# A change to a kernel

A Trainium2 kernel in Tile for eight cores. Each change is traced through the code before it is run; then its result is given, and at the end why.

## The inputs

From the reference program:

~~~python
kernel_name = 'mk_flamingo_gated_d2_seqx_r8_4fc3f5'
~~~

The reference program's inputs, by name, type and shape, before any split over the cores:

~~~text
x: bfloat16 [16, 128, 128]
ctx_1024: bfloat16 [16, 120, 128]
g_xattn: bfloat16 [2]
g_ffn: bfloat16 [2]
L0_xattn_Wq: bfloat16 [128, 128]
L0_xattn_bq: bfloat16 [128]
L0_xattn_Wk: bfloat16 [128, 128]
L0_xattn_bk: bfloat16 [128]
L0_xattn_Wv: bfloat16 [128, 128]
L0_xattn_bv: bfloat16 [128]
L0_xattn_Wo: bfloat16 [128, 128]
L0_xattn_bo: bfloat16 [128]
L0_ffn_norm_scale: bfloat16 [128]
L0_ffn_wg: bfloat16 [128, 16]
L0_ffn_bg: bfloat16 [16]
L0_ffn_w1: bfloat16 [16, 128, 256]
L0_ffn_b1: bfloat16 [16, 256]
L0_ffn_w2: bfloat16 [16, 128, 128]
L0_ffn_b2: bfloat16 [16, 128]
L1_xattn_Wq: bfloat16 [128, 128]
L1_xattn_bq: bfloat16 [128]
L1_xattn_Wk: bfloat16 [128, 128]
L1_xattn_bk: bfloat16 [128]
L1_xattn_Wv: bfloat16 [128, 128]
L1_xattn_bv: bfloat16 [128]
L1_ffn_W_exp: bfloat16 [128, 512]
L1_ffn_b_exp: bfloat16 [512]
L1_ffn_up_weights: bfloat16 [9, 256, 2, 2]
L1_ffn_up_bias: bfloat16 [512]
L1_ffn_down_weights: bfloat16 [9, 256, 2, 2]
L1_ffn_W_con: bfloat16 [512, 128]
L1_ffn_b_con: bfloat16 [128]
L1_ffn_down_bias: bfloat16 [128]
~~~

## The kernel

This version passes the check below. Parts that the changes do not touch are left out, as marked.

~~~python
import math
import numpy as np
import ml_dtypes
import concourse.bass as bass
from concourse import mybir
ACTF = mybir.ActivationFunctionType
ALU = mybir.AluOpType
AX = mybir.AxisListType
F32 = mybir.dt.float32
BF16 = mybir.dt.bfloat16
CORES = ("core_a", "core_b", "hbm")
S, M, D, E = 128, 120, 128, 16
EPS = 1e-5
BIG = 3.0e38
def input_shard_spec():
    return {"x": (CORES, None, None), "ctx_1024": (CORES, None, None)}
C_ID = 0
C_MASK = 128
C_EROW = 132
C_N = 136
# ... lines 21 to 41 left out
def kernel(tc, ins, outs):
# ... lines 43 to 52 left out
    ):
        def prep(shape=(128, 512), dt=F32, tag="prep"):
            return ps.tile(list(shape), dt, name=tag, bufs=2 if tag in ("big0", "big1") else 1)
        def small(b, shape=(128, 512), dt=F32):
            return ps.tile(list(shape), dt, name=f"small{b}", bufs=1)
        def big(b, shape=(128, 512)):
            return ps.tile(list(shape), F32, name=f"big{b}", bufs=2)
        def sb(b, shape, dt, name, bufs=1):
            return a.tile(list(shape), dt, name=f"{name}_{b}", bufs=bufs)
        def tile(name, shape, dt=BF16):
            return w.tile(list(shape), dt, name=name)
        def load(t, src, eng=nc.sync):
            eng.dma_start(out=t, in_=src)
        row = lambda n: ins[n].rearrange("(r d) -> r d", d=128)
        colv = lambda n: ins[n].rearrange("(r p) -> p r", p=128)
        x_in = tile("x_in", [128, 2, 128])
        ct = tile("ct", [128, C_N])
        wk, wq, wv, wo = [tile(n, [128, 128]) for n in ("wk", "wq", "wv", "wo")]
        ctx = tile("ctx", [128, 2, 128])
        cols = tile("cols", [128, 14])
        brow = tile("brow", [1, 3, 128])
        gat = tile("gat", [128, 4])
# ... lines 75 to 79 left out
        zs = tile("zs", [64, 28, 128])
        ut = tile("ut", [64, 16 * 127])
        dt_ = tile("dt_", [64, 16 * 127])
        uv = tile("uv", [128, 2, 2, 4])
        dv = tile("dv", [128, 2, 2, 4])
        wexp = tile("wexp", [128, 512])
        wcon = tile("wcon", [128, 4, 128])
        wq1, wk1, wv1 = [tile(n, [128, 128]) for n in ("wq1", "wk1", "wv1")]
        brow2 = tile("brow2", [2, 128])
        upw = ins["L1_ffn_up_weights"].rearrange("k q a b -> k (q a b)")
        dnw = ins["L1_ffn_down_weights"].rearrange("k q a b -> k (q a b)")
        uoff = [16 * (2 ** k - 1) for k in range(7)]
        doff = [sum(2 ** (10 - q) for q in range(k)) for k in range(7)]
        w1d = ins["L0_ffn_w1"].rearrange("e h d -> h e d")
        ones = tile("ones", [128, 128])
        nc.vector.memset(ones[:], 1.0)
        hot = tile("hot", [128, 512])
        nc.gpsimd.memset(hot[:], 1.0)
        def heat(n, cols=256):
            heater = prep((128, 512), F32, "spare")
            for _ in range(n):
                nc.tensor.matmul(heater[:, 0:cols], hot[:, 0:128], hot[:, 0:cols], start=True, stop=True)
        load(x_in[:], ins["x"].rearrange("b s d -> s b d"))
        load(ct[:], cst[:, :])
        load(wk[:], ins["L0_xattn_Wk"][:, :])
        load(ctx[:M], ins["ctx_1024"].rearrange("b s d -> s b d"))
        load(wq[:], ins["L0_xattn_Wq"][:, :])
        load(cols[:, 1:2], colv("L0_xattn_bk"))
# ... lines 108 to 156 stand in the diff
            load(brow2[0:1], row("L1_ffn_b_con"))
            load(brow2[1:2], row("L1_ffn_down_bias"))
        mhalf = tile("mhalf", [128, 2], F32)
        nc.vector.memset(mhalf[:], -0.5)
        epsv = tile("epsv", [128, 2], F32)
        nc.vector.memset(epsv[:, 0:1], EPS)
        nc.vector.memset(epsv[:, 1:2], EPS * EPS / (1.0 + EPS))
        warm = tile("warm", [128, 4], F32)
        nc.scalar.activation(warm[:, 0:1], mhalf[:, 0:1], ACTF.Exp)
        negm = [tile(f"negm{b}", [128, 4, 32]) for b in range(2)]
        lpad = [tile(f"lpad{b}", [128, 20], F32) for b in range(2)]
        vaug = [tile(f"vaug{b}", [128, E, 9]) for b in range(2)]
        for b in range(2):
# ... lines 170 to 175 stand in the diff
            st = sb(b, [128, 6], F32, "st" + tag)
            mv = sb(b, [128, 2], F32, "mv" + tag)
            v = sb(b, [128, n], F32, "v" + tag)
            nc.vector.bn_stats(st[:], xt)
            nc.vector.bn_aggr(mv[:], st[:])
            nc.vector.tensor_tensor(v[:], mv[:, 1:2].broadcast_to([128, n]), epsv[:, 0:n], ALU.add)
            return mv, v
        def rpow(b, v, tag, n=1):
            r = sb(b, [128, n], F32, "r" + tag)
            nc.gpsimd.tensor_tensor(r[:], v[:], mhalf[:, 0:n], ALU.pow)
            return r
        def center(b, xt, mv, r, tag):
            xn = sb(b, [128, 128], BF16, "xn" + tag)
            nc.vector.tensor_scalar(xn[:], xt, mv[:, 0:1], r, op0=ALU.subtract, op1=ALU.mult)
            return xn
        def tsmall(b, t):
            p = small(b, (128, 128), BF16)
            transpose(p[:], t[:])
            return p
        x1, base, x2, x3 = [None] * 2, [None] * 2, [None] * 2, [None] * 2
        wT = tile("wT", [128, 4, 128])
        vec = tile("vec", [128, 3], F32)
        ctxT = tile("ctxT", [128, 2, M])
        kbd = [tile(f"kbd{b}", [128, 4, M]) for b in range(2)]
        tg = tile("tg", [128, 4], F32)
        mask = ct[:, C_MASK:C_MASK + 4].unsqueeze(2).broadcast_to([128, 4, M])
        mv, v, r1, xn1, xnT, qT = [None] * 2, [None] * 2, [None] * 2, [None] * 2, [None] * 2, [None] * 2
        for b in range(2):
            mv[b], v[b] = ln_stats(b, x_in[:, b], "1")
            r1[b] = rpow(b, v[b], "1")
        heat(6, 512)
        pw = prep((128, 128), BF16)
        transpose(pw[:], wk[:])
        nc.vector.tensor_copy(wT[:, 0], pw[:])
        for b in range(2):
            xn1[b] = center(b, x_in[:, b], mv[b], r1[b][:], "1")
        pc = prep((128, 2, 128), BF16, "big1")
        for b in range(2):
            nc.tensor.transpose(pc[:, b, 0:M], ctx[:M, b], ct[:M, C_ID:C_ID + M])
        nc.scalar.copy(ctxT[:], pc[:, :, 0:M])
        p = tsmall(0, xn1[0])
        xnT[0] = sb(0, [128, 128], BF16, "xnT")
        nc.scalar.copy(xnT[0][:], p[:])
        pw = prep((128, 128), BF16)
        transpose(pw[:], wq[:])
        nc.scalar.copy(wT[:, 1], pw[:])
        pk = prep((128, 2, M), F32, "big1")
        nc.tensor.matmul(pk[:], wT[:, 0], ctxT[:], start=True, stop=True)
        p = tsmall(1, xn1[1])
        xnT[1] = sb(1, [128, 128], BF16, "xnT")
        nc.scalar.copy(xnT[1][:], p[:])
        nc.vector.tensor_copy(vec[:, 0:2], cols[:, 0:2])
        nc.vector.scalar_tensor_tensor(kbd[0][:], pk[:, 0].unsqueeze(1).broadcast_to([128, 4, M]), vec[:, 1:2], mask,
# ... lines 229 to 237 stand in the diff
            return pq
        def query(b, pq):
            qT[b] = sb(b, [128, 128], BF16, "qT")
            nc.vector.tensor_scalar(qT[b][:], pq[:], vec[:, 0:1], 8.0 ** -0.5, op0=ALU.add, op1=ALU.mult)
        def max_mm(b, j, tag):
            rr = slice(32 * j, 32 * j + 32)
            s1 = prep((128, 4, M), F32, tag)
            nc.tensor.matmul(s1[:].rearrange("p i k -> p (i k)"), qT[b][rr], kbd[b][rr].rearrange("p i k -> p (i k)"),
                             start=True, stop=True)
            return s1
        def max_red(b, j, s1):
            nc.vector.tensor_reduce(negm[b][:, j, 0:4], s1[:], axis=AX.X, op=ALU.max, negate=True)
        nT, pT = [None] * 2, [None] * 2
        def max_t(b, eng):
            pn = tsmall(b, negm[b][:].rearrange("p j c -> p (j c)").unsqueeze(1)[:, 0])
            nT[b] = sb(b, [128, 128], BF16, "nT")
            (nc.scalar.copy if eng else nc.vector.tensor_copy)(nT[b][:], pn[:])
            pT[b] = sb(b, [128, 4, 4, 128], BF16, "pT")
        def prob_mm(b, js, tags):
            s2 = [prep((128, 512), F32, t) for t in tags]
            for i in range(4):
                for j, s in zip(js, s2):
                    rr = slice(32 * j, 32 * j + 32)
                    o = s[:M, i * 128:i * 128 + 128]
                    nc.tensor.matmul(o, kbd[b][rr, i], qT[b][rr], start=True, stop=False)
                    nc.tensor.matmul(o, ct[rr, C_EROW + i:C_EROW + i + 1].broadcast_to([32, M]), nT[b][rr],
                                     start=False, stop=True)
            return s2
        def prob_exp(b, j, s):
            nc.scalar.activation(pT[b][:M, j].rearrange("p i q -> p (i q)"), s[:M], ACTF.Exp)
        po = [None] * 2
        def pv_mm(b, hs):
            if hs[0] == 0:
                po[b] = small(b, (128, E, 9))
            for h in hs:
                nc.tensor.matmul(po[b][:, h], pT[b][:M, h // 4, h % 4], vaug[b][:M, h], start=True, stop=True)
        obs = [None] * 2
        def attn_o(b):
            rec = sb(b, [128, E], F32, "rec")
            nc.vector.reciprocal(rec[:], po[b][:, :, 8])
            ob = obs[b] = sb(b, [128, E, 8], BF16, "ob")
            nc.vector.tensor_tensor(ob[:], po[b][:, :, 0:8], rec[:].unsqueeze(2).broadcast_to([128, E, 8]), ALU.mult)
        def attn_w(b):
            pot = small(b, (128, 128), BF16)
            transpose(pot[:], obs[b][:].rearrange("p h d -> p (h d)"))
            oT = sb(b, [128, 128], BF16, "oT")
            nc.vector.tensor_copy(oT[:], pot[:])
            px = small(b, (128, 128))
            nc.tensor.matmul(px[:], oT[:], wT[:, 3], start=True, stop=True)
            return px
# ... lines 288 to 347 stand in the diff
        dgu = tile("dgu", [128, 4, 4, 128])
        dgd = tile("dgd", [128, 4, 4, 128])
        def diag_u(j, eng):
            eng.tensor_tensor(dgu[:, j], ident4,
                              cu[:, j // 2, j % 2].rearrange("p a b -> p (a b)").unsqueeze(2).broadcast_to([128, 4, 128]),
                              ALU.mult)
        def diag_d(i, eng):
# ... lines 355 to 372 stand in the diff
                src = ut[0:nn, uoff[k]:uoff[k] + 16 * lo].rearrange("n (j r w c) -> n c j w r", j=4, w=2, c=2)
# ... lines 374 to 392 stand in the diff
            v2 = sb(b, [128, 2], F32, "v2")
            r2[b] = sb(b, [128, 2], F32, "r2")
            nc.vector.bn_stats(st[:], x1[b][:])
            nc.vector.bn_aggr(mv2[b][:], st[:])
            nc.vector.tensor_tensor(v2[:], mv2[b][:, 1:2].broadcast_to([128, 2]), epsv[:], ALU.add)
            nc.gpsimd.tensor_tensor(r2[b][:, 1:2], v2[:, 1:2], mhalf[:, 0:1], ALU.pow)
            return v2
        def ln2_p(b, v2):
            nc.gpsimd.tensor_tensor(r2[b][:, 0:1], v2[:, 0:1], mhalf[:, 0:1], ALU.pow)
        def ln2_b(b):
            xn = center(b, x1[b][:], mv2[b], r2[b][:, 1:2], "2")
            return tsmall(b, xn)
        def ln2_c(b, p, eng):
            if eng:
                nc.scalar.activation(xn2T[b][:], p[:], ACTF.Copy, scale=vec[:, 2:3])
# ... lines 408 to 424 stand in the diff
            th[b] = sb(b, [128, 16], F32, "th")
            nc.scalar.activation(th[b][:], lpad[b][:, 0:16], ACTF.Tanh, bias=nmx[b][:], scale=0.5)
        def router_c(b, pg):
            nc.vector.tensor_copy(gT[b][:], pg[:])
            gscr = nc.dram_tensor(f"gscr{b}", [16, 128], BF16)
            nc.sync.dma_start(out=gscr[:, :], in_=gT[b][:])
            nc.sync.dma_start(out=gbc[b][:], in_=gscr[:, :].rearrange("(a e) t -> a e t", a=1).broadcast_to([128, 16, 128]))
        def ffn_base_a(b):
            xf = sb(b, [128, 128], F32, "xf")
            nc.gpsimd.tensor_scalar(xf[:], x1[b][:], mv2[b][:, 0:1], r2[b][:, 0:1], op0=ALU.subtract, op1=ALU.mult)
            return xf
        def ffn_base_b(b, xf):
            base[b] = tile(f"base{b}", [128, 128], F32)
            nc.vector.scalar_tensor_tensor(base[b][:], xf[:], tg[:, 2:3], x1[b][:], op0=ALU.mult, op1=ALU.add)
        py, vs = [None] * 2, [[None] * 4 for _ in range(2)]
        hs, sas, ubs = {}, {}, {}
        cycle = ["big0", "big1", "prep", "big0", "big1", "spare"]
        turn = [0]
        def bank(shape=(128, 512), dt=F32):
# ... lines 444 to 456 stand in the diff
                                 start=False, stop=(ei == 3))
        def h_all(b, q):
            h_bias(b, q)
            for c in range(2):
                h_mm(b, q, c)
        def silu(b, q):
            sas[b, q] = sb(b, [128, 512], BF16, "sa", 2)
            nc.scalar.activation(sas[b, q][:], hs[b, q][0][:], ACTF.Silu, scale=1.702)
        def lin(b, q):
            ubs[b, q] = sb(b, [128, 512], BF16, "ub", 2)
            nc.scalar.copy(ubs[b, q][:], hs[b, q][1][:])
        def glu(b, q):
            sc = sb(b, [128, 512], BF16, "sc", 2)
            nc.vector.tensor_scalar(sc[:], sas[b, q][:], kclamp, 1.0 / 1.702, op0=ALU.min, op1=ALU.mult)
            u = sb(b, [128, 512], BF16, "u", 2)
            nc.vector.tensor_scalar(u[:], ubs[b, q][:], -6.0, 8.0, op0=ALU.max, op1=ALU.min)
            vs[b][q] = sb(b, [128, 512], BF16, "v", 4)
            nc.vector.tensor_tensor(vs[b][q][:], sc[:], u[:], ALU.mult)
        def moe_y0(b):
            py[b] = small(b, (128, 128))
            nc.tensor.matmul(py[b][:], gT[b][:], b2[:], start=True, stop=False)
        ss = {}
        def moe_s(b, q, eng=nc.vector):
            ss[b, q] = sb(b, [128, 512], BF16, "s", 4)
            eng.tensor_tensor(ss[b, q][:], vs[b][q][:], gbc[b][:, 4 * q:4 * q + 4].rearrange("p e t -> p (e t)"), ALU.mult)
        def moe_y(b, q, last=False):
            for ei in range(4):
# ... lines 484 to 490 stand in the diff
            for k in ks:
                lo = 2 ** k
                t = tile(f"g{k}", [128, 4, 2, lo])
                g = fus[:, 0:8].rearrange("p (j l) -> p j l", j=4) if k == 1 else gcur[0]
                nc.gpsimd.tensor_tensor(
                    t[:], fus[:, fuo[k]:fuo[k] + 8 * lo].rearrange("p (j w l) -> p j w l", j=4, w=2),
                    g.unsqueeze(2).broadcast_to([128, 4, 2, lo]), ALU.mult)
                gcur[0] = t[:].rearrange("p j w l -> p j (w l)")
        def router_b1(b):
            dn = sb(b, [128, 16], F32, "dn")
            nc.vector.tensor_scalar(dn[:], th[b][:], -1.0, 1.0, op0=ALU.mult, op1=ALU.add)
            nu = sb(b, [128, 16], F32, "nu")
            nc.vector.scalar_tensor_tensor(nu[:], th[b][:], 1.0, sel[b][:], op0=ALU.add, op1=ALU.mult)
# ... lines 504 to 507 left out
            nc.vector.scalar_tensor_tensor(gs[:], nu[:], 1.0, rd[:], op0=ALU.mult, op1=ALU.mult, accum_out=sm[:])
# ... lines 509 to 511 left out
            nc.vector.tensor_scalar(gb[:], gs[:], rs[:], None, op0=ALU.mult)
            return gb
        def router_b2(b, gb):
# ... lines 515 to 600 stand in the diff
            nc.scalar.copy(v1[:M], pv1[:M])
        fds = tile("fds", [128, 1016])
        fdo = [sum(2 ** (9 - q) for q in range(k)) for k in range(7)]
        def sel_down():
            fd = [bank((128, 512)), bank((128, 504))]
            for k in range(7):
# ... lines 607 to 609 left out
                for rw in range(2):
                    nc.tensor.matmul(dst.rearrange("p (n c) -> p n c", c=2), zs[0:r, 14 + 2 * k + rw], src[:, rw],
                                     start=(rw == 0), stop=(rw == 1))
            nc.scalar.copy(fds[:, 0:512], fd[0][:])
            nc.scalar.copy(fds[:, 512:1016], fd[1][:])
        hcur = [fds[:, fdo[6]:fdo[6] + 8]]
        def path_down():
            for k in range(5, -1, -1):
                nn = 2 ** (8 - k)
                t = tile(f"h{k}", [128, nn, 2])
                nc.gpsimd.tensor_tensor(
                    t[:], fds[:, fdo[k]:fdo[k] + 2 * nn].rearrange("p (n c) -> p n c", c=2),
                    hcur[0].unsqueeze(2).broadcast_to([128, nn, 2]), ALU.mult)
                hcur[0] = t[:].rearrange("p n c -> p (n c)")
        def coef_down():
            d7 = dv[:, 0].rearrange("p n (w c) -> p w n c", w=2)
            d8 = dv[:, 1].rearrange("p n (w c) -> p w n c", w=2)
            for i1 in range(2):
                nc.gpsimd.tensor_tensor(cd[:, i1], d7, d8[:, i1].unsqueeze(3).broadcast_to([128, 2, 2, 2]), ALU.mult)
# ... lines 629 to 635 left out
        def fold_up_t():
            pe = bank((128, 4, 128), BF16)
            for j in range(4):
                transpose(pe[:, j], wexp[:, j * 128:j * 128 + 128])
            nc.scalar.copy(wexpT[:], pe[:])
        def fold_up_a():
            pp_ = bank((128, 4, 128))
            pgb = bank((128, 4))
            for j in range(4):
                nc.tensor.matmul(pp_[:, j], gcur[0][:, j], wexpT[:, j], start=True, stop=True)
                nc.tensor.matmul(pgb[:, j:j + 1], gcur[0][:, j], cols[:, 9 + j:10 + j], start=True, stop=True)
            nc.scalar.copy(PT[:], pp_[:])
            nc.scalar.copy(gb_[:], pgb[:])
        def fold_up_b():
            pwu = bank()
            for j in range(4):
                nc.tensor.matmul(pwu[:], PT[:, j], dgu[:, j].rearrange("p i o -> p (i o)"), start=(j == 0), stop=(j == 3))
            nc.scalar.copy(wup[:].rearrange("p j o -> p (j o)"), pwu[:])
        def fold_up_c():
            tb = tile("tb", [128, 4, 4], F32)
            nc.gpsimd.tensor_tensor(tb[:], cu[:].rearrange("p a b c d -> p (c d) (a b)"),
                                    gb_[:].unsqueeze(1).broadcast_to([128, 4, 4]), ALU.mult)
            t1 = tile("tb1", [128, 4, 2], F32)
            nc.gpsimd.tensor_tensor(t1[:], tb[:, :, 0:2], tb[:, :, 2:4], ALU.add)
            t2 = tile("tb2", [128, 4], F32)
            nc.gpsimd.tensor_tensor(t2[:], t1[:, :, 0], t1[:, :, 1], ALU.add)
            nc.gpsimd.tensor_tensor(ubias[:], t2[:], cols[:, 5:9], ALU.add)
        def fold_down_a():
            pwc = bank((128, 4, 128))
            for j in range(4):
                for i in range(4):
                    nc.tensor.matmul(pwc[:, j], dgd[:, i, j], wcon[:, i], start=(i == 0), stop=(i == 3))
            nc.scalar.copy(wc[:], pwc[:])
        def fold_down_b():
            pwd = bank((128, 4, 128))
            h = hcur[0].rearrange("p (j i) -> p j i", j=4)
# ... lines 672 to 735 stand in the diff
            prT = sb(b, [128, 128], BF16, "prT")
            nc.vector.tensor_copy(prT[:M], pp[:M])
            rs = sb(b, [128, 1], F32, "rs1")
# ... lines 739 to 745 stand in the diff
            x3[b] = tile(f"x3_{b}", [128, 128], F32)
            nc.vector.scalar_tensor_tensor(x3[b][:], pos[:], rg[:], x2[b][:], op0=ALU.mult, op1=ALU.add)
            mv_, v_ = ln_stats(b, x3[b][:], "4")
            st4[b] = mv_, rpow(b, v_, "4")
        every = [tile(f"every{b}", [128, 8, 128]) for b in B2]
        mine = [tile(f"mine{b}", [128, 128]) for b in B2]
        ubT = tile("ubT", [128, 128])
        nc.gpsimd.memset(ubT[:], 0.0)
# ... lines 754 to 764 stand in the diff
            p = tsmall(b, center(b, x3[b][:], st4[b][0], st4[b][1][:], "4"))
            xT = sb(b, [128, 128], BF16, "xT4")
            nc.vector.tensor_copy(xT[:], p[:])
            return xT
        def ffn_up(b, xT):
            for i in range(4):
                nc.tensor.matmul(ph[b][:, i * 128:i * 128 + 128], wup[:, i], xT[:], start=False, stop=(i == 3))
            gl[b] = sb(b, [128, 4, 128], BF16, "gl")
            nc.scalar.activation(gl[b][:].rearrange("p i t -> p (i t)"), ph[b][:], ACTF.Gelu)
        def ffn_down(b):
            pf = small(b, (128, 128))
            nc.tensor.matmul(pf[:], ones[0:2, 0:128], brow2[:], start=True, stop=False)
# ... lines 777 to 797 stand in the diff
        xT1 = ffn_t(1)
        ffn_up(1, xT1)
        ffn_down(0)
        ffn_down(1)
        od = out.rearrange("(r t) (u v) d -> t r u (v d)", t=2, v=8)
        with tc.collective(replica_groups=[list(range(8))], shared_outs=[every[0][:], every[1][:]], sems=2) as cc:
            incs = []
            for b in B2:
                incs.append(cc.remote_dma_broadcast_einops(every[b][:], mine[b][:], remote_sem=cc.sems[b],
# ... lines 807 to 811 left out
~~~

## The check

Each version is built for the chip and then run in the instruction-level simulator with its race detector on. The run must end, and the outputs must be finite and agree with the reference within bounds. A version can fail by a data race, a semaphore race, a deadlock, NaN or inf, wrong values, a read of memory that it has not written, or a refusal by the build. The simulator fills memory that was never written with NaN and refuses most reads of bytes that still belong to an earlier tile. Tile gives a tile its slot at its first write; tiles of one tag take their slots in the order in which the code first writes them, while other ready work may be reordered; a deadlock over slots is found when the kernel is built.

## Change 1, to the kernel above

~~~diff
--- before.py
+++ after.py
@@ -108,49 +108,52 @@
         load(cols[:, 0:1], colv("L0_xattn_bq"))
         load(wv[:], ins["L0_xattn_Wv"][:, :])
         load(wo[:], ins["L0_xattn_Wo"][:, :])
+        load(wk1[:], ins["L1_xattn_Wk"][:, :])
+        load(wq1[:], ins["L1_xattn_Wq"][:, :])
+        load(cols[:, 4:5], colv("L1_xattn_bk"))
+        load(cols[:, 3:4], colv("L1_xattn_bq"))
         load(gat[:, 0:2], ins["g_xattn"].rearrange("(a e) -> a e", a=1).broadcast_to([128, 2]))
         load(gat[:, 2:4], ins["g_ffn"].rearrange("(a e) -> a e", a=1).broadcast_to([128, 2]))
         load(cols[:, 13:14], colv("L0_xattn_bv"))
         load(brow[:, 1], row("L0_xattn_bo"))
+        load(wv1[:], ins["L1_xattn_Wv"][:, :])
+        load(brow[:, 2], row("L1_xattn_bv"))
         for t in range(2):
             load(uv[:, t], upw[7 + t].rearrange("(n o f) -> o n f", n=2, f=4))
         zsd = csel[:, :].rearrange("p (z q) -> p z q", q=128)
         load(zs[:, 0:14], zsd[:, 0:14])
-        for k in range(7):
+        def up_load(k, eng):
             f = 4 * 2 ** k
             nn = 2 ** (6 - k)
             load(ut[0:nn, uoff[k]:uoff[k] + 4 * f].rearrange("n (j f) -> n j f", j=4),
-                 upw[k].rearrange("(j n f) -> n j f", j=4, f=f))
+                 upw[k].rearrange("(j n f) -> n j f", j=4, f=f), eng)
+        for k in range(3):
+            up_load(k, nc.sync)
         load(cols[:, 2:3], colv("L0_ffn_norm_scale"))
-        b1z = tile("b1z", [128, 256])
+        b1z = tile("b1z", [64, 256])
         nc.vector.memset(b1z[:], 0.0)
-        load(b1z[0:16], ins["L0_ffn_b1"][:, :])
+        for c in range(2):
+            load(b1z[32 * c:32 * c + 16], ins["L0_ffn_b1"][:, :])
         load(wg[:], ins["L0_ffn_wg"][:, :])
         load(bg[:], ins["L0_ffn_bg"].rearrange("(a e) -> a e", a=1).broadcast_to([128, 16]))
         load(w1[:, 0:4], w1d[:, 0:4])
         load(w1[:, 4:10], w1d[:, 4:10])
         load(w1[:, 10:16], w1d[:, 10:16])
+        for t in range(2):
+            load(dv[:, t], dnw[7 + t].rearrange("(n o f) -> o n f", n=2, f=4))
         load(b2[:], ins["L0_ffn_b2"][:, :])
-        load(zs[:, 14:28], zsd[:, 14:28])
         load(w2[:], ins["L0_ffn_w2"].rearrange("e h d -> h e d"))
-        load(wk1[:], ins["L1_xattn_Wk"][:, :])
-        load(wq1[:], ins["L1_xattn_Wq"][:, :])
-        load(wv1[:], ins["L1_xattn_Wv"][:, :])
         def down_load(k, eng):
             r = 2 ** k
             nn = 2 ** (8 - k)
             load(dt_[0:r, doff[k]:doff[k] + 4 * nn].rearrange("r (n f) -> r n f", n=nn),
                  dnw[k].rearrange("(n r f) -> r n f", n=nn, f=4), eng)
-        down_load(5, nc.sync)
-        down_load(6, nc.sync)
         load(wexp[:], ins["L1_ffn_W_exp"][:, :])
-        load(cols[:, 3:4], colv("L1_xattn_bq"))
-        load(cols[:, 4:5], colv("L1_xattn_bk"))
-        load(brow[:, 2], row("L1_xattn_bv"))
+        load(zs[:, 14:28], zsd[:, 14:28])
+        for k in range(7):
+            down_load(k, nc.sync)
         def late_loads():
             load(cols[:, 9:13], colv("L1_ffn_b_exp"))
-            for t in range(2):
-                load(dv[:, t], dnw[7 + t].rearrange("(n o f) -> o n f", n=2, f=4))
             load(wcon[:], ins["L1_ffn_W_con"].rearrange("(j o) d -> o j d", j=4))
         def last_loads():
             load(cols[:, 5:9], colv("L1_ffn_up_bias"))
@@ -170,6 +173,8 @@
             nc.gpsimd.memset(negm[b][:], 0.0)
             nc.gpsimd.memset(vaug[b][:], 1.0)
             nc.gpsimd.memset(lpad[b][:], BIG)
+        for k in (6, 5, 4):
+            up_load(k, nc.gpsimd)
         def transpose(outp, in_, k=128):
             nc.tensor.transpose(outp, in_, ct[:k, C_ID:C_ID + k])
         def ln_stats(b, xt, tag, n=1):
@@ -229,9 +234,8 @@
                                        op0=ALU.add, op1=ALU.mult)
         kT1 = tile("kT1", [128, M])
         nc.scalar.activation(kT1[:], pk[:, 1], ACTF.Identity, bias=vec[:, 1:2])
+        up_load(3, nc.gpsimd)
         nc.gpsimd.tensor_tensor(kbd[1][:], kT1[:].unsqueeze(1).broadcast_to([128, 4, M]), mask, ALU.mult)
-        for k in range(2):
-            down_load(k, nc.gpsimd)
         def query_mm(b):
             pq = small(b, (128, 128))
             nc.tensor.matmul(pq[:], wT[:, 1], xnT[b][:], start=True, stop=True)
@@ -288,60 +292,6 @@
         def attn_x(b, px):
             x1[b] = tile(f"x1_{b}", [128, 128], F32)
             nc.vector.scalar_tensor_tensor(x1[b][:], px[:], tg[:, 0:1], xr[:, b], op0=ALU.mult, op1=ALU.add)
-        pq0 = query_mm(0)
-        pq1 = query_mm(1)
-        query(0, pq0)
-        heat(1)
-        s = {}
-        s[0, 0] = max_mm(0, 0, "big0")
-        s[0, 1] = max_mm(0, 1, "big0")
-        max_red(0, 0, s[0, 0])
-        query(1, pq1)
-        max_red(0, 1, s[0, 1])
-        pw = prep((128, 2, 128), BF16)
-        transpose(pw[:, 0], wv[:])
-        transpose(pw[:, 1], wo[:])
-        nc.scalar.copy(wT[:, 2:4], pw[:])
-        nc.scalar.activation(tg[:], gat[:], ACTF.Tanh)
-        heat(1, 512)
-        s[0, 2] = max_mm(0, 2, "big0")
-        pv = prep((128, 2, 128), F32)
-        for b in range(2):
-            nc.tensor.matmul(pv[:M, b], ctxT[:, b], wT[:, 2], start=True, stop=True)
-            nc.scalar.copy(vaug[b][:M, :, 0:8], pv[:M, b].rearrange("p (h d) -> p h d", d=8))
-        max_red(0, 2, s[0, 2])
-        heat(1, 512)
-        s[0, 3] = max_mm(0, 3, "big0")
-        max_red(0, 3, s[0, 3])
-        s[1, 0] = max_mm(1, 0, "big1")
-        s[1, 1] = max_mm(1, 1, "big1")
-        pb = prep((128, 128))
-        nc.tensor.matmul(pb[:], cols[:, 13:14].broadcast_to([128, 128]), wT[:, 3], start=True, stop=False)
-        nc.tensor.matmul(pb[:], ones[0:1, 0:128], brow[:, 1], start=False, stop=True)
-        tgo = tile("tgo", [128, 128], F32)
-        nc.scalar.activation(tgo[:], pb[:], ACTF.Copy, scale=tg[:, 0:1])
-        xr = tile("xr", [128, 2, 128], F32)
-        for b in range(2):
-            nc.gpsimd.tensor_tensor(xr[:, b], tgo[:], x_in[:, b], ALU.add)
-        for k in range(2, 5):
-            down_load(k, nc.gpsimd)
-        heat(1, 512)
-        max_t(0, 1)
-        max_red(1, 0, s[1, 0])
-        s[1, 2] = max_mm(1, 2, "big1")
-        max_red(1, 1, s[1, 1])
-        e0 = prob_mm(0, range(4), ("big0", "big0", "spare", "prep"))
-        s[1, 3] = max_mm(1, 3, "big1")
-        max_red(1, 2, s[1, 2])
-        max_red(1, 3, s[1, 3])
-        for j in range(4):
-            prob_exp(0, j, e0[j])
-        max_t(1, 0)
-        e1 = prob_mm(1, range(2), ("big1", "big1"))
-        pv_mm(0, range(0, 16))
-        e1 += prob_mm(1, (2, 3), ("big0", "big0"))
-        for j in range(4):
-            prob_exp(1, j, e1[j])
         ident4 = ct[:, C_ID:C_ID + 128].unsqueeze(1).broadcast_to([128, 4, 128])
         cu = tile("cu", [128, 2, 2, 2, 2])
         cd = tile("cd", [128, 2, 2, 2, 2])
@@ -355,18 +305,20 @@
             eng.tensor_tensor(dgd[:, i], ident4,
                               cd[:, i // 2, i % 2].rearrange("p a b -> p (a b)").unsqueeze(2).broadcast_to([128, 4, 128]),
                               ALU.mult)
-        for j1 in range(2):
-            for j0 in range(2):
-                nc.gpsimd.tensor_tensor(
-                    cu[:, j1, j0],
-                    uv[:, 1].rearrange("p i0 (i1 c) -> p c i1 i0", c=2)[:, j1],
-                    uv[:, 0].rearrange("p n (i0 c) -> p n c i0", c=2)[:, j1, j0].unsqueeze(1).broadcast_to([128, 2, 2]),
-                    ALU.mult)
-        diag_u(0, nc.gpsimd)
-        fu = [prep((128, 504), F32, "prep"), prep((128, 512), F32, "spare")]
+        def coef_up():
+            for j1 in range(2):
+                for j0 in range(2):
+                    nc.gpsimd.tensor_tensor(
+                        cu[:, j1, j0],
+                        uv[:, 1].rearrange("p i0 (i1 c) -> p c i1 i0", c=2)[:, j1],
+                        uv[:, 0].rearrange("p n (i0 c) -> p n c i0", c=2)[:, j1, j0].unsqueeze(1).broadcast_to([128, 2, 2]),
+                        ALU.mult)
+        fu = [None, None]
         fuo = [8 * (2 ** k - 1) for k in range(7)]
         fus = tile("fus", [128, 1016])
         def sel_up(ks):
+            if ks[0] == 0:
+                fu[0], fu[1] = prep((128, 504), F32, "big0"), prep((128, 512), F32, "big0")
             for k in ks:
                 nn, lo = 2 ** (6 - k), 2 ** k
                 dst = fu[1][:, 0:512] if k == 6 else fu[0][:, fuo[k]:fuo[k] + 8 * lo]
@@ -374,19 +326,14 @@
                 for c in range(2):
                     nc.tensor.matmul(dst.rearrange("p (j w r) -> p j w r", j=4, w=2), zs[0:nn, 2 * k + c], src[:, c],
                                      start=(c == 0), stop=(c == 1))
-        attn_o(0)
-        sel_up(range(4))
-        px0 = attn_w(0)
-        sel_up((4,))
-        attn_x(0, px0)
-        sel_up((5, 6))
-        nc.scalar.copy(fus[:, 0:504], fu[0][:])
-        nc.scalar.copy(fus[:, 504:1016], fu[1][:])
         xn2T = [tile(f"xn2T{b}", [128, 128]) for b in range(2)]
         gT = [tile(f"gT{b}", [16, 128]) for b in range(2)]
         gbc = [tile(f"gbc{b}", [128, E, 128]) for b in range(2)]
         mv2, r2 = [None] * 2, [None] * 2
-        nc.vector.tensor_scalar(vec[:, 2:3], cols[:, 2:3], (1.0 + EPS) ** -0.5, None, op0=ALU.mult)
+        def moe_const():
+            nc.vector.tensor_scalar(vec[:, 2:3], cols[:, 2:3], (1.0 + EPS) ** -0.5, None, op0=ALU.mult)
+            b1o = b1z[32:48, 1:256:2]
+            nc.vector.tensor_scalar(b1o, b1o, 1.0, None, op0=ALU.add)
         def ln2_a(b):
             st = sb(b, [128, 6], F32, "st2")
             mv2[b] = sb(b, [128, 2], F32, "mv2")
@@ -408,17 +355,22 @@
             else:
                 nc.vector.tensor_scalar(xn2T[b][:], p[:], vec[:, 2:3], None, op0=ALU.mult)
         nmx, sel, th = [None] * 2, [None] * 2, [None] * 2
-        def router_a(b):
+        def router_l(b):
             pl = small(b, (128, 16))
             nc.tensor.matmul(pl[:], xn2T[b][:], wg[:], start=True, stop=True)
+            return pl
+        mx = [None] * 2
+        def router_a(b, pl):
             lp = lpad[b]
             nc.vector.tensor_tensor(lp[:, 0:16], pl[:], bg[:], ALU.add)
-            mx = sb(b, [128, 8], F32, "mx")
-            nc.vector.max(mx[:], lp[:])
+            mx[b] = sb(b, [128, 8], F32, "mx")
+            nc.vector.max(mx[b][:], lp[:])
             nmx[b] = sb(b, [128, 1], F32, "nmx")
-            nc.vector.tensor_scalar(nmx[b][:], mx[:, 4:5], -0.5, None, op0=ALU.mult)
+            nc.vector.tensor_scalar(nmx[b][:], mx[b][:, 4:5], -0.5, None, op0=ALU.mult)
+        def router_s(b):
+            lp = lpad[b]
             rep = sb(b, [128, 20], F32, "rep")
-            nc.vector.match_replace(rep[:], mx[:], lp[:], -BIG)
+            nc.vector.match_replace(rep[:], mx[b][:], lp[:], -BIG)
             sel[b] = sb(b, [128, 16], F32, "sel")
             nc.vector.tensor_tensor(sel[b][:], rep[:, 0:16], lp[:, 0:16], ALU.not_equal)
         def router_t(b):
@@ -444,13 +396,12 @@
             turn[0] += 1
             return prep(shape, dt, cycle[(turn[0] - 1) % 6])
         def h_bias(b, q):
-            hs[b, q] = []
-            for c in range(2):
-                h = bank()
-                nc.tensor.matmul(h[:], b1z[:, c:256:2],
-                                 ct[:, C_ID + 4 * q:C_ID + 4 * q + 4].unsqueeze(2).broadcast_to([128, 4, 128]),
+            hs[b, q] = [bank(), bank()]
+            for c, h in enumerate(hs[b, q]):
+                o = C_ID + 32 * c + 4 * q
+                nc.tensor.matmul(h[:], b1z[32 * c:32 * c + 32, c:256:2],
+                                 ct[32 * c:32 * c + 32, o:o + 4].unsqueeze(2).broadcast_to([32, 4, 128]),
                                  start=True, stop=False)
-                hs[b, q].append(h)
         def h_mm(b, q, c):
             for ei in range(4):
                 nc.tensor.matmul(hs[b, q][c][:, ei * 128:ei * 128 + 128], w1[:, 4 * q + ei, c:256:2], xn2T[b][:],
@@ -484,7 +435,7 @@
                 nc.tensor.matmul(py[b][:], ss[b, q][:, ei * 128:ei * 128 + 128], w2[:, 4 * q + ei],
                                  start=False, stop=(last and ei == 3))
         def moe_x(b):
-            x2[b] = tile(f"x2_{b}", [128, 128], F32)
+            x2[b] = tile(f"x2_{b}", [128, 128])
             nc.vector.scalar_tensor_tensor(x2[b][:], py[b][:], tg[:, 2:3], base[b][:], op0=ALU.mult, op1=ALU.add)
         gcur = [None]
         def path_up(ks):
@@ -515,86 +466,42 @@
             pg = small(b, (16, 128), BF16)
             transpose(pg[:], gb[:])
             return pg
-        v20 = ln2_a(0)
-        b1o = b1z[0:16, 1:256:2]
-        nc.vector.tensor_scalar(b1o, b1o, 1.0, None, op0=ALU.add)
-        ln2_p(0, v20)
-        xf0 = ffn_base_a(0)
-        path_up(range(1, 5))
-        nc.scalar.activation(warm[:, 1:2], mhalf[:, 0:1], ACTF.Silu)
-        pv_mm(1, range(16))
-        attn_o(1)
-        h_bias(0, 0)
-        p = ln2_b(0)
-        px1 = attn_w(1)
-        ln2_c(0, p, 0)
-        attn_x(1, px1)
-        v21 = ln2_a(1)
-        for c in range(2):
-            h_mm(0, 0, c)
-        router_a(0)
-        silu(0, 0)
-        router_t(0)
-        lin(0, 0)
-        h_all(0, 1)
-        p = ln2_b(1)
-        gb0 = router_b1(0)
-        ln2_c(1, p, 1)
-        silu(0, 1)
-        lin(0, 1)
-        pg0 = router_b2(0, gb0)
-        router_c(0, pg0)
-        router_a(1)
-        h_all(1, 0)
-        router_t(1)
-        silu(1, 0)
-        lin(1, 0)
-        ln2_p(1, v21)
-        xf1 = ffn_base_a(1)
-        path_up((5, 6))
-        glu(0, 0)
-        gb1 = router_b1(1)
-        h_all(0, 2)
-        silu(0, 2)
-        lin(0, 2)
-        pg1 = router_b2(1, gb1)
-        router_c(1, pg1)
-        glu(0, 1)
-        late_loads()
-        ffn_base_b(0, xf0)
-        for j in range(1, 4):
-            diag_u(j, nc.gpsimd)
         def h_group(b, q):
             h_all(b, q)
             silu(b, q)
             lin(b, q)
         k1 = tile("k1", [128, 2, M])
-        cq = tile("cq", [1, 2, M])
+        cq = tile("cq", [128, 2, M], F32)
+        wqc = tile("wqc", [128, 128])
+        wqm = tile("wqm", [128, 1], F32)
+        wqj = tile("wqj", [128, 128])
         v1 = tile("v1", [128, 2, 128])
         AT = tile("AT", [128, 128])
         kq = tile("kq", [128, 1], F32)
         kqb = tile("kqb", [128, 1])
         wv1T = tile("wv1T", [128, 128])
         def l1_kv_a():
-            pa = bank((128, 128))
-            nc.tensor.matmul(pa[:], wk1[:], wq1[:], start=True, stop=True)
+            nc.scalar.activation(wqj[:], wq1[:], ACTF.Copy, scale=-1.0 / 128, accum_out=wqm[:])
+            nc.scalar.activation(wqc[:], wq1[:], ACTF.Identity, bias=wqm[:])
+            pa = prep((128, 128))
+            nc.tensor.matmul(pa[:], wk1[:], wqc[:], start=True, stop=True)
             nc.scalar.copy(AT[:], pa[:])
-            pb = bank((128, 4))
-            nc.tensor.matmul(pb[:, 0:1], wq1[:], cols[:, 4:5], start=True, stop=True)
+            pb = prep((128, 4), F32, "spare")
+            nc.tensor.matmul(pb[:, 0:1], wqc[:], cols[:, 4:5], start=True, stop=True)
             nc.tensor.matmul(pb[:, 1:2], wk1[:], cols[:, 3:4], start=True, stop=True)
             nc.scalar.copy(kq[:], pb[:, 0:1])
             nc.scalar.copy(kqb[:], pb[:, 1:2])
-            pvt = bank((128, 128), BF16)
+            pvt = prep((128, 128), BF16)
             transpose(pvt[:], wv1[:])
             nc.scalar.copy(wv1T[:], pvt[:])
         def l1_kv_b():
-            pk1 = bank((128, 2, M))
+            pk1 = prep((128, 2, M), F32, "spare")
             nc.tensor.matmul(pk1[:], AT[:], ctxT[:], start=True, stop=True)
             nc.scalar.activation(k1[:], pk1[:], ACTF.Identity, bias=kq[:])
-            pcq = bank((1, 2, M))
-            nc.tensor.matmul(pcq[:], kqb[:], ctxT[:], start=True, stop=True)
+            pcq = prep((128, 2, M))
+            nc.tensor.matmul(pcq[:], kqb[:].broadcast_to([128, 128]), ctxT[:], start=True, stop=True)
             nc.scalar.copy(cq[:], pcq[:])
-            pv1 = bank((128, 2, 128))
+            pv1 = prep((128, 2, 128), F32, "spare")
             for b in range(2):
                 nc.tensor.matmul(pv1[:M, b], ones[0:1, 0:M], brow[:, 2], start=True, stop=False)
                 nc.tensor.matmul(pv1[:M, b], ctxT[:, b], wv1T[:], start=False, stop=True)
@@ -672,64 +579,27 @@
             for j in range(4):
                 nc.tensor.matmul(pwd[:, j], h[:, j], wc[:, j], start=True, stop=True)
             nc.scalar.copy(wdn[:], pwd[:])
-        glu(1, 0)
-        h_group(1, 1)
-        glu(0, 2)
-        sel_down()
-        path_down()
-        coef_down()
-        for i in range(3):
-            diag_d(i, nc.gpsimd)
-        h_group(0, 3)
-        ffn_base_b(1, xf1)
-        glu(1, 1)
-        l1_kv_a()
-        h_group(1, 2)
-        glu(0, 3)
-        fold_up_t()
-        h_group(1, 3)
-        nc.scalar.activation(warm[:, 2:3], mhalf[:, 0:1], ACTF.Exp)
-        moe_y0(0)
-        moe_s(0, 0)
-        moe_s(0, 1)
-        glu(1, 2)
-        moe_y(0, 0)
-        moe_y(0, 1)
-        moe_s(0, 2)
-        moe_s(0, 3)
-        l1_kv_b()
-        moe_y(0, 2)
-        moe_y(0, 3, True)
-        glu(1, 3)
-        moe_x(0)
-        fold_up_a()
         B2 = range(2)
         st3 = [None] * 2
-        mv_, v_ = ln_stats(0, x2[0][:], "3")
-        st3[0] = mv_, rpow(0, v_, "3")
-        diag_d(3, nc.gpsimd)
-        last_loads()
-        moe_y0(1)
-        for q in range(4):
-            moe_s(1, q)
-            moe_y(1, q, q == 3)
-        fold_up_b()
-        fold_down_a()
         psc, pr, ssum = [None] * 2, [None] * 2, [None] * 2
         st4 = [None] * 2
         def l1_scores(b):
-            psc[b] = prep((128, M), F32, f"big{b}")
-            nc.tensor.matmul(psc[b][:], ones[0:1, 0:128], cq[:, b], start=True, stop=False)
-            p = tsmall(b, center(b, x2[b][:], st3[b][0], st3[b][1][:], "3"))
+            p = tsmall(b, x2[b])
             xT = sb(b, [128, 128], BF16, "xT3")
             nc.vector.tensor_copy(xT[:], p[:])
-            nc.tensor.matmul(psc[b][:], xT[:], k1[:, b], start=False, stop=True)
+            psc[b] = small(b, (128, M))
+            nc.tensor.matmul(psc[b][:], xT[:], k1[:, b], start=True, stop=True)
+        def l1_stats(b):
+            _, v_ = ln_stats(b, x2[b][:], "3")
+            st3[b] = rpow(b, v_, "3")
         def l1_probs(b):
+            sc = sb(b, [128, M], F32, "scr")
+            nc.vector.scalar_tensor_tensor(sc[:], psc[b][:], st3[b][:], cq[:, b], op0=ALU.mult, op1=ALU.add)
             nm = sb(b, [128, 1], F32, "nm")
-            nc.vector.tensor_reduce(nm[:], psc[b][:], axis=AX.X, op=ALU.max, negate=True)
+            nc.vector.tensor_reduce(nm[:], sc[:], axis=AX.X, op=ALU.max, negate=True)
             pr[b] = sb(b, [128, M], BF16, "pr")
             ssum[b] = sb(b, [128, 1], F32, "ssum")
-            nc.scalar.activation(pr[b][:], psc[b][:], ACTF.Exp, bias=nm[:], accum_out=ssum[b][:])
+            nc.scalar.activation(pr[b][:], sc[:], ACTF.Exp, bias=nm[:], accum_out=ssum[b][:])
         def l1_out(b):
             pp = small(b, (128, 128), BF16)
             transpose(pp[:M], pr[b][:])
@@ -739,7 +609,7 @@
             nc.vector.reciprocal(rs[:], ssum[b][:])
             rg = sb(b, [128, 1], F32, "rg")
             nc.vector.tensor_scalar(rg[:], rs[:], tg[:, 1:2], None, op0=ALU.mult)
-            pos = prep((128, 128), F32, f"big{b}")
+            pos = small(b, (128, 128))
             nc.tensor.matmul(pos[:], prT[:M], v1[:M, b], start=True, stop=True)
             return pos, rg
         def l1_x(b, pos, rg):
@@ -754,11 +624,11 @@
         ph, gl = [None] * 2, [None] * 2
         def ffn_bias():
             fold_up_c()
-            pu = prep((4, 128), BF16, "prep")
+            pu = bank((4, 128), BF16)
             transpose(pu[:], ubias[:])
             nc.scalar.copy(ubT[0:4], pu[:])
-        def ffn_up0(b, tag):
-            ph[b] = prep((128, 512), F32, tag)
+        def ffn_up0(b):
+            ph[b] = bank()
             nc.tensor.matmul(ph[b][:], ubT[:], ct[:, C_ID:C_ID + 4].unsqueeze(2).broadcast_to([128, 4, 128]),
                              start=True, stop=False)
         def ffn_t(b):
@@ -777,21 +647,164 @@
             for i in range(4):
                 nc.tensor.matmul(pf[:], gl[b][:, i], wdn[:, i], start=False, stop=(i == 3))
             nc.vector.scalar_tensor_tensor(mine[b][:], pf[:], tg[:, 3:4], x3[b][:], op0=ALU.mult, op1=ALU.add)
+        pq0 = query_mm(0)
+        pq1 = query_mm(1)
+        query(0, pq0)
+        query(1, pq1)
+        s = {}
+        for j, t in enumerate(("big0", "big0", "big1", "big1")):
+            s[0, j] = max_mm(0, j, t)
+        max_red(0, 0, s[0, 0])
+        max_red(0, 1, s[0, 1])
+        pw = prep((128, 2, 128), BF16)
+        transpose(pw[:, 0], wv[:])
+        transpose(pw[:, 1], wo[:])
+        nc.scalar.copy(wT[:, 2:4], pw[:])
+        heat(1, 512)
+        s[1, 0] = max_mm(1, 0, "big0")
+        pv = prep((128, 2, 128), F32)
+        for b in range(2):
+            nc.tensor.matmul(pv[:M, b], ctxT[:, b], wT[:, 2], start=True, stop=True)
+        for b in range(2):
+            nc.scalar.copy(vaug[b][:M, :, 0:8], pv[:M, b].rearrange("p (h d) -> p h d", d=8))
+        max_red(0, 2, s[0, 2])
+        s[1, 1] = max_mm(1, 1, "big0")
+        nc.scalar.activation(tg[:], gat[:], ACTF.Tanh)
+        pb = prep((128, 128), F32, "spare")
+        nc.tensor.matmul(pb[:], cols[:, 13:14].broadcast_to([128, 128]), wT[:, 3], start=True, stop=False)
+        nc.tensor.matmul(pb[:], ones[0:1, 0:128], brow[:, 1], start=False, stop=True)
+        max_red(0, 3, s[0, 3])
+        tgo = tile("tgo", [128, 128], F32)
+        xr = tile("xr", [128, 2, 128], F32)
+        s[1, 2] = max_mm(1, 2, "big1")
+        nc.scalar.activation(tgo[:], pb[:], ACTF.Copy, scale=tg[:, 0:1])
+        for b in range(2):
+            nc.gpsimd.tensor_tensor(xr[:, b], tgo[:], x_in[:, b], ALU.add)
+        l1_kv_a()
+        max_red(1, 0, s[1, 0])
+        max_t(0, 1)
+        s[1, 3] = max_mm(1, 3, "big1")
+        e0 = prob_mm(0, (0, 1), ("spare", "prep"))
+        max_red(1, 1, s[1, 1])
+        e0 += prob_mm(0, (2, 3), ("big0", "big0"))
+        for j in range(4):
+            prob_exp(0, j, e0[j])
+        max_red(1, 2, s[1, 2])
+        max_red(1, 3, s[1, 3])
+        max_t(1, 0)
+        pv_mm(0, range(0, 8))
+        e1 = prob_mm(1, range(4), ("big1", "big1", "spare", "prep"))
+        pv_mm(0, range(8, 16))
+        for j in range(4):
+            prob_exp(1, j, e1[j])
+        l1_kv_b()
+        nc.scalar.activation(warm[:, 1:2], mhalf[:, 0:1], ACTF.Silu)
+        coef_up()
+        for j in range(3):
+            diag_u(j, nc.gpsimd)
+        attn_o(0)
+        sel_up((0, 1, 2))
+        px0 = attn_w(0)
+        sel_up((3, 4))
+        pv_mm(1, range(16))
+        moe_const()
+        attn_x(0, px0)
+        v20 = ln2_a(0)
+        attn_o(1)
+        sel_up((5,))
+        px1 = attn_w(1)
+        sel_up((6,))
+        nc.scalar.copy(fus[:, 0:504], fu[0][:])
+        nc.scalar.copy(fus[:, 504:1016], fu[1][:])
+        turn[0] = 1
+        h_bias(0, 0)
+        p = ln2_b(0)
+        attn_x(1, px1)
+        ln2_c(0, p, 0)
+        v21 = ln2_a(1)
+        pl0 = router_l(0)
+        for c in range(2):
+            h_mm(0, 0, c)
+        router_a(0, pl0)
+        silu(0, 0)
+        router_s(0)
+        router_t(0)
+        lin(0, 0)
+        h_all(0, 1)
+        p = ln2_b(1)
+        gb0 = router_b1(0)
+        ln2_c(1, p, 1)
+        silu(0, 1)
+        lin(0, 1)
+        pl1 = router_l(1)
+        h_all(0, 2)
+        pg0 = router_b2(0, gb0)
+        router_c(0, pg0)
+        router_a(1, pl1)
+        router_t(1)
+        router_s(1)
+        silu(0, 2)
+        lin(0, 2)
+        gb1 = router_b1(1)
+        ln2_p(0, v20)
+        xf0 = ffn_base_a(0)
+        ln2_p(1, v21)
+        xf1 = ffn_base_a(1)
+        path_up(range(1, 7))
+        pg1 = router_b2(1, gb1)
+        router_c(1, pg1)
+        late_loads()
+        glu(0, 0)
+        h_group(0, 3)
+        glu(0, 1)
+        h_group(1, 0)
+        glu(0, 2)
+        h_group(1, 1)
+        glu(0, 3)
+        h_group(1, 2)
+        glu(1, 0)
+        h_group(1, 3)
+        last_loads()
+        nc.scalar.activation(warm[:, 2:3], mhalf[:, 0:1], ACTF.Exp)
+        ffn_base_b(0, xf0)
+        ffn_base_b(1, xf1)
+        glu(1, 1)
+        diag_u(3, nc.gpsimd)
+        coef_down()
+        for i in range(4):
+            diag_d(i, nc.gpsimd)
+        moe_y0(0)
+        for q in range(4):
+            moe_s(0, q)
+            moe_y(0, q, q == 3)
+        glu(1, 2)
+        moe_x(0)
+        glu(1, 3)
+        l1_stats(0)
         l1_scores(0)
+        moe_y0(1)
+        for q in range(4):
+            moe_s(1, q)
+            moe_y(1, q, q == 3)
+        l1_probs(0)
         moe_x(1)
-        mv_, v_ = ln_stats(1, x2[1][:], "3")
-        st3[1] = mv_, rpow(1, v_, "3")
-        l1_probs(0)
-        ffn_bias()
+        l1_stats(1)
         l1_scores(1)
+        fold_up_t()
+        fold_up_a()
         o0 = l1_out(0)
         l1_probs(1)
+        sel_down()
+        path_down()
+        fold_up_b()
+        fold_down_a()
+        l1_x(0, *o0)
+        o1 = l1_out(1)
+        nc.scalar.activation(warm[:, 3:4], mhalf[:, 0:1], ACTF.Gelu)
         fold_down_b()
-        l1_x(0, *o0)
-        nc.scalar.activation(warm[:, 3:4], mhalf[:, 0:1], ACTF.Gelu)
-        ffn_up0(0, "prep")
-        ffn_up0(1, "spare")
-        o1 = l1_out(1)
+        ffn_bias()
+        ffn_up0(0)
+        ffn_up0(1)
         xT0 = ffn_t(0)
         l1_x(1, *o1)
         ffn_up(0, xT0)
~~~

### Trace

1. The hunks in order.
 - Loads: `wk1`, `wq1`, `wv1`, `cols` 3 and 4, `brow[:, 2]`, `dv` move earlier. `up_load` and `down_load` are split between sync and gpsimd. `b1z` becomes [64, 256], filled at rows 0 and 32.
 - The main sequence moves to the end of the file.
 - `coef_up`, `sel_up` (two `big0` tiles) and `moe_const` become functions.
 - The router splits into `router_l`, `router_a`, `router_s`; `h_bias` uses K=32.
 - `x2` becomes bf16.
 - L1: `wqc`, `wqm`, `wqj`, `cq` [128,2,M] F32; `prep`/`spare` instead of `bank`; `psc` and `pos` on `small`.
 - `ffn_bias` and `ffn_up0` take `bank()`; a new call order starts the rotation with `turn[0] = 1`.

2. Does each moved load precede its reader? `l1_kv_a` reads `wk1`, `wq1`, `wv1` and `cols` 3:5, all loaded in the first block; `l1_kv_b` reads `brow[:, 2]`, also there. `dv` is read by `coef_down`, much later. `ut` is written for k=0..2 on sync, k=6,5,4 on gpsimd after the memsets, and k=3 after `kT1`; `sel_up` is called afterwards for all seven. At k=6, nn=1, f=256, the region is columns 16·63=1008 to 2032 = 16·127, the end of `ut`. `down_load` runs k=0..6 before `sel_down`. `cols[:, 9:13]` and `wcon` come in `late_loads`, before `fold_up_a` and `fold_down_a`; `cols[:, 5:9]` and `brow2` come in `last_loads`, before `ffn_bias`. Every byte has a writer first.

3. Does `h_bias` read unwritten rows or pick wrong experts? The memset covers all 64 rows; loads fill 0:16 and 32:48. For c=1, q=3: o = 0+32+12 = 44, so the operand is `ct[32:64, 44:48]`, ones at rows 44..47, which are experts 12..15 of the second copy. For c=0, q=0 it is rows 0..3. `moe_const` adds 1 to rows 32:48 at odd columns, and c=1 reads odd columns of rows 32:64. It is called before `h_bias(0, 0)`. Values match the earlier form.

4. Row tiles: c=0 runs at rows 0, c=1 at rows 32, which the PSUM page of the Trainium skill forbids into one bank at once. `[bank(), bank()]` gives different tiles, hence different banks. The following `h_mm` spans all 128 rows, so it includes the row group of the bias matmul rather than sitting beside it. Start partitions 0 and 32 are legal tile positions.

5. PSUM slots in the attention part: do tags cycle? `s[0,0..3]` take big0, big0, big1, big1. `s[1,0]` and `s[1,1]` reuse big0 after `max_red(0,0)` and `max_red(0,1)`. `s[1,2]` and `s[1,3]` reuse big1 after `max_red(0,2)` and `max_red(0,3)`, each already written above. `e0` takes spare and prep after the L1 copies of `kq`, `kqb` and `wv1T`, then big0 twice after `max_red(1,0)` and `max_red(1,1)`. `e1` takes big1 twice after `max_red(1,2)` and `max_red(1,3)`, then spare and prep after `prob_exp(0,0)` and `prob_exp(0,1)`. `pk1`, `pcq`, `pv1` follow `prob_exp(1,2)` and `prob_exp(1,3)`. `fu[0]` and `fu[1]` take big0 after `prob_exp(0,2)` and `prob_exp(0,3)`; `fu[1]` is first written at k=6, with no big0 tile in between. Each release depends on earlier work.

6. The rotation: `turn[0] = 1` makes the first tag `cycle[1]`. Groups take: (0,0) big1, prep; (0,1) big0, big1; (0,2) spare, big0; (0,3) big1, prep; (1,0) big0, big1; (1,1) spare, big0; (1,2) big1, prep; (1,3) big0, big1. Sixteen calls leave index 17 % 6 = 5, so `fold_up_t` gets spare, `fold_up_a` big0 and big1, `sel_down` prep and big0, `fold_up_b` big1, `fold_down_a` spare, `fold_down_b` big0, `pu` big1, `ph[0]` prep, `ph[1]` big0. Readers of each predecessor are ACT instructions issued before.

7. SBUF slots: `sa` and `ub` have 2 per batch, yet `silu(0, 2)` stands before `glu(0, 0)`. Is that a cycle? `silu(0, 2)` waits for `sas[0,0]`, released by `glu(0, 0)` on VectorE. That needs only `silu(0,0)` and `lin(0,0)`, earlier on ACT. VectorE work ahead of it, `router_b1(1)` and `router_c(1, pg1)`, needs `th[1]` (ACT, before `silu(0, 2)`) and a PE transpose in `router_b2(1)`, standing before h(0,3). No edge returns. The last case, `silu(1, 3)`, waits for `glu(1, 1)`, which needs `silu(1,1)`, `lin(1,1)`; ahead of it are `glu(1,0)` and `ffn_base_b`, fed by `xf` on gpsimd. `v` and `s` have four slots for four quarters. The suspected cycle is only a wait.

8. `small` tiles. `small0`: `p`, `pq0`, `pn`, `po`, `pot`, `px`, `p`, `pl0`, `pg0`, `py`, `p`, `psc`, `pp`, `pos`, `p`, `pf`; each is read before the next is written. In `l1_scores`, `xT` copies `p` before `psc` is written. `small1` likewise: `pl1` is read in `router_a(1, pl1)` before `router_b2(1, gb1)`.

9. The L1 algebra. `wqm` = −mean over the free axis of each row of `wq1`; `wqc` = `wq1` + `wqm`, so every row sums to zero. `pa` contracts the partition axis of both weights, leaving `wqc`'s free axis as the input axis of x. Hence x2·k1 equals (x2 − mean)·k1, and `scalar_tensor_tensor` multiplies by the power from `l1_stats` and adds `cq`. `kq` is also built from `wqc`, so the `bk` term is centred too. `kqb[:].broadcast_to([128, 128])` as stationary gives the same `cq` on all 128 rows. The earlier form was r·(x−mean)·k1 + cq, the same sum. Bf16 roundings differ slightly.

10. Operand legality. Transpose of bf16 `x2` writes a bf16 PSUM tile. The new vector op has one PSUM input, `psc`; `cq`, the scalar and `sc` are in SBUF and F32. `wqm` accumulates in F32. `pcq` is 240 fp32, within one bank. No gpsimd operand is in PSUM. Does any stale `st3` tuple use remain? `l1_probs` takes `st3[b][:]`, and `ffn_t` uses `st4`.

11. Other calls: `router_s` precedes `router_b1` for both batches; `diag_u(3)` precedes `fold_up_b`; four `diag_d` precede `fold_down_a`; `path_up(range(1, 7))` follows the `fus` copies and precedes `fold_up_a`. `xr` and `tgo` exist before `attn_x`. The collective lines do not change.

12. Weighing: no certain fault was met. The riskiest place is the third `silu` into a two-slot tag, closed by `glu(0, 0)` needing only earlier `silu(0,0)` and `lin(0,0)`. What remains is the precision of bf16 `x2`, a rounding of about 2^-9 relative. The forecast is a pass.

Verdict before the run: it passes the check (chance of passing: 82 in 100).

### Result

The version passed the check.

## Why change 1 passed

A near version read memory that it had not written, or went out of bounds:

~~~text
concourse.bass_interp.WorkerFailure: Worker process crashed during simulation: 1 (exit code 1), 2 (exit code 1), 3 (exit code 1), 4 (exit code 1), 5 (exit code 1), 6 (exit code 1), 7 (exit code 1), 8 (exit code 1)
Worker 1 raised RuntimeError: Attempt to read data for sbuf tensor dt__122 (id: 23) accessed memory that's uninitialized
(The other workers' errors are in this exception's `raised`, and on stderr.)
~~~

From that version to this one:

~~~diff
--- before.py
+++ after.py
@@ -151,5 +151,5 @@
         load(wexp[:], ins["L1_ffn_W_exp"][:, :])
         load(zs[:, 14:28], zsd[:, 14:28])
-        for k in range(1, 7):
+        for k in range(7):
             down_load(k, nc.sync)
         def late_loads():
~~~

The place where this could most easily have broken is the regrouping of the weight loads: change 1 removes `down_load(5, nc.sync)`, `down_load(6, nc.sync)`, the `for k in range(2):` pair and the `for k in range(2, 5):` block on gpsimd, and puts one loop in their stead. The line that keeps it right is `for k in range(7):` before `down_load(k, nc.sync)`. `sel_down` runs `for k in range(7):` over the source for every k, so each block of `dt_` needs its own load.

The near version looped `for k in range(1, 7):`. Then no instruction wrote the k=0 block: partition `0:1`, columns from `doff[0]` = 0 for 4·256 = 1024 elements. Its run stopped with a read of `dt__122` that is "uninitialized", which fits the name `dt_`. The likely reader is the k=0 matmul pair in `sel_down`; the message does not name the instruction, and the line that forms `src` there is left out. For a read like this one the rule is the checker's: memory never written may not be read.

The other moved loads hold as well: `up_load` covers 0 to 2, then 6, 5, 4, then 3, all before `sel_up`.

On a chip. No chip run of this version is shown, and a pass in the simulator leaves that open.

The trace in hindsight. The forecast was right. Step 2 decided it: it counted "`down_load` runs k=0..6 before `sel_down`", the very count that the near version got wrong. It did not recount the `dt_` columns as it did those of `ut`; they end at 2032 = 16·127.

Step 6 holds on a recount: `turn[0] = 1` and sixteen calls leave index 17 % 6 = 5, and the tags from `fold_up_t` (spare) to `ph[1]` (big0) follow as it lists them.

Step 1 is false in two places. It says that "`up_load` and `down_load` are split between sync and gpsimd", but after the change only `up_load` is split: all seven `down_load` calls go to `nc.sync`, and it was the earlier version that split them. It also says that `sel_up` becomes a function, but `def sel_up(ks):` stood there before; the change moves the allocation of `fu` into it and gives both tiles the tag `big0`. Neither slip touches the forecast, since step 2 counts the loads rightly.

The pass settles the doubt about the third `silu` into a two-slot tag and about bf16 `x2` within the check's bounds. Step 2 rested partly on the left-out lines of `sel_down`.

To carry over. When the loads of one tile are split or merged over several loops and queues, list the indices that all the loops cover together and compare them with the indices that the consumer's loop reads.
